# A change to a kernel

A Trainium2 kernel in raw Bass. Each change is traced through the code before it is run; then its result is given, and at the end why.

## The inputs

The reference program's inputs, by name, type and shape:

~~~text
x: float32 [16, 1024, 512]
ctx_768: float32 [16, 64, 384]
L0_xattn_Wq: float32 [512, 512]
L0_xattn_Wk: float32 [384, 512]
L0_xattn_Wv: float32 [384, 512]
L0_xattn_Wo: float32 [512, 512]
L0_xattn_bo: float32 [512]
L0_ffn_gate_w: bfloat16 [32, 512]
L0_ffn_bias: float32 [32]
L0_ffn_W1: bfloat16 [32, 512, 256]
L0_ffn_W3: bfloat16 [32, 512, 256]
L0_ffn_W2: bfloat16 [32, 256, 512]
L0_ffn_sw1: bfloat16 [256, 512]
L0_ffn_sw3: bfloat16 [256, 512]
L0_ffn_sw2: bfloat16 [512, 256]
~~~

## The kernel

This version passes the check below. Parts that the changes do not touch are left out, as marked.

~~~python
# ... lines 1 to 3 stand in the diff
F32 = mybir.dt.float32
F32R = mybir.dt.float32r
F16 = mybir.dt.float16
BF16 = mybir.dt.bfloat16
I32 = mybir.dt.int32
U32 = mybir.dt.uint32
ALU = mybir.AluOpType
ACT = mybir.ActivationFunctionType
AX = mybir.AxisListType
P = 128
B, S, D = 16, 1024, 512
SKV, DC = 64, 384
H, DH = 8, 64
KD, KC = D // P, DC // P
PAIRS = H // 2
E, TOP, CAP, I = 32, 4, 512, 256
TOKENS = B * S
TILES = TOKENS // P
GROUPS = TILES // 4
TPB = S // P
SLOTS = E * CAP
KI = I // P
ROW = D + E
PAD = CAP
EPS = 1e-5
# ... lines 29 to 42 stand in the diff
    return t if 0 <= t < TILES else None
# ... lines 44 to 49 left out
def roots_at(n):
    k = (n - ROOTS) // 2
    return k if (n - ROOTS) % 2 == 0 and 0 <= k < TILES // 2 + LATER else None
# ... lines 53 to 55 left out
def kv_job(n):
    for bp in range(PAIRB):
        for q in range(2):
# ... lines 59 to 64 stand in the diff
    if count > 0:
        eng.wait_ge(sem, count)
def build(nc, x, xT, ctxT, wqT, wk, wv, wo, bo, gateT, bias, w1, w3, w2, sw1T, sw3T, sw2T, out):
# ... lines 68 to 70 left out
def tokens_and_experts(nc, x, xT, ctxT, wqT, wk, wv, wo, bo, gateT, bias, w1, w3, w2, sw1T, sw3T, sw2T, out, x2aug, table):
    stack = ExitStack()
    with stack:
        ident = stack.enter_context(nc.sbuf_tensor("ident", [P, P], F32))
        memory = ExitStack()
        def sb(name, shape, dt):
            return memory.enter_context(nc.sbuf_tensor(name, shape, dt))
        def pb(name):
            return memory.enter_context(nc.psum_tensor(name, [P, 512], F32))
        def sem(name):
            return stack.enter_context(nc.semaphore(name))
        wqc = sb("wqc", [P, PAIRS, D], F32)
        wo_sb = sb("wo_sb", [P, PAIRS, D], F32)
        kbd = sb("kbd", [P, 2, PAIRS, P], F32)
        vbd = sb("vbd", [P, 2, PAIRS, P], F32)
        wk_sb = sb("wk_sb", [P, KC, H * DH], F32)
# ... lines 87 to 100 stand in the diff
        bo_parts = sb("bo_parts", [SKV, D], F32R)
        ctx_sb = sb("ctx_sb", [P, KC, 2, SKV], F32)
        xr = sb("xr", [P, 4 * XRING, D], F32)
        up_sb = sb("up_sb", [P, KD, 2 * I], BF16)
        down_sb = sb("down_sb", [P, KI, D], F32R)
        head0 = sb("head0", [SKV, P], F32R)
        gate_sb = sb("gate_sb", [P, KD, E], BF16)
# ... lines 108 to 114 stand in the diff
        rsum = sb("rsum", [P, H], F32)
        st1 = sb("st1", [P, 4, 6], F32)
        mv = sb("mv", [P, 2, 2, 2, 2], F32)
        nt = sb("nt", [P, 2, 4], F32)
# ... lines 119 to 124 stand in the diff
        best = sb("best", [P, 4, 8], F32)
        taken = sb("taken", [P, 4, E + TOP], F32)
        member = sb("member", [P, 4, E], BF16)
        before = sb("before", [P, E], BF16)
# ... lines 129 to 132 left out
        over = sb("over", [P, 4, E], F32)
# ... lines 134 to 138 left out
        tok = sb("tok", [P, TILES], I32)
        slot = sb("slot", [P, 2, 4, TOP], I32)
# ... lines 141 to 147 stand in the diff
        kv_ps = PREP_ps[:, :].rearrange("p (q b j) -> p q b j", q=PAIRS, b=2)
        wk_loaded, wv_loaded, wo_loaded, wq_loaded = sem("wk_loaded"), sem("wv_loaded"), sem("wo_loaded"), sem("wq_loaded")
        bo_loaded, ffn_loaded, down_loaded, fill_stored = sem("bo_loaded"), sem("ffn_loaded"), sem("down_loaded"), sem("fill_stored")
        zero_set, fill_set, const_set, ident_set = sem("zero_set"), sem("fill_set"), sem("const_set"), sem("ident_set")
# ... lines 152 to 154 left out
        fill = xr[:, 10, 0:SLOTS // P].bitcast(I32)
        down_raw = xr[:, 11, :].bitcast(BF16).rearrange("p (c d) -> p c d", c=KI)
# ... lines 157 to 177 stand in the diff
        g_done, u_done = sem("g_done"), sem("u_done")
        g_free, u_free = sem("g_free"), sem("u_free")
        th_done, ht_hi, ht_lo = sem("th_done"), sem("ht_hi"), sem("ht_lo")
        lexp_done, lexp_plus, score_done, biased_done = sem("lexp_done"), sem("lexp_plus"), sem("score_done"), sem("biased_done")
# ... lines 182 to 184 left out
        over_done, placed, spread, slots_ready = sem("over_done"), sem("placed"), sem("spread"), sem("slots_ready")
# ... lines 186 to 191 left out
        def prep_bank(b, j):
            if b:
                return PREP_ps
            return (PREP_ps, U_ps, G_ps, O_ps, U_ps, G_ps, O_ps, U_ps)[j]
# ... lines 196 to 198 left out
        def x_tile(t):
            return xr[:, t % (4 * XRING), :]
# ... lines 201 to 203 left out
        with nc.Block() as block:
            @block.sync
            def _(sp):
# ... lines 207 to 209 left out
                def load_tokens(g, k):
# ... lines 211 to 215 left out
                    if g == 3 and k == 0:
                        sp.wait_ge(bo_ready, 1)
# ... lines 218 to 226 stand in the diff
                    sp.dma_start(wqc[:, :, :], wqT.rearrange("(c p) d -> p c d", p=P)).then_inc(wq_loaded, 16)
                    for r in (0, 32):
                        sp.dma_start(bo_raw[r:r + 1], bo.rearrange("(a d) -> a d", a=1)).then_inc(bo_loaded, 16)
# ... lines 230 to 247 left out
                def step(n):
# ... lines 249 to 261 left out
                    g = group_at(n, W_STORE)
# ... lines 263 to 268 stand in the diff
                        sp.dma_start(x2_tiles[t][:, 0:D], x2[:, t % 2, :]).then_inc(x2_stored[t % 2], 16)
                        g, i = t // 4, t % 4
                        after(sp, u_done, g * 4 - 6)
                        for n_lo, part, turned in ((x2_hi, x2_h, x2t_h), (x2_lo, x2_l, x2t_l)):
                            sp.wait_ge(n_lo, t + 1)
                            sp.dma_start_transpose(turned[:, g % 2, :, i * P:(i + 1) * P], part[:, :]).then_inc(x2_turned, 16)
                    t = at(n, XT_LOAD)
# ... lines 276 to 282 stand in the diff
                for n in range(STEPS):
# ... lines 284 to 288 left out
            def _(pe):
                def scores(t):
                    b = t // TPB
                    if t % TPB == 0:
                        pe.wait_ge(prep_hi, b * 8 + 4)
# ... lines 294 to 305 stand in the diff
                def mix(t):
                    b = t // TPB
# ... lines 308 to 320 stand in the diff
                def logits(t):
# ... lines 322 to 344 left out
                def down_tile(bank, i):
                    m = 0
                    for c in range(KI):
                        for part in (ht_h, ht_l):
                            last = pe.matmul(bank[:, :], part[:, c, i * P:(i + 1) * P], down_sb[:, c, :],
                                             start=(m == 0), stop=(m == 2 * KI - 1))
# ... lines 351 to 356 stand in the diff
                    pe.matmul(rank_ps, earlier[:, :], member[:, :, :], start=True, stop=False)
# ... lines 358 to 364 stand in the diff
                def kv(n, bp, q):
                    w = (wk_sb, wv_sb)[q]
                    pe.wait_ge(ctx_loaded, bp * 32 + 32)
                    if bp == 0:
# ... lines 369 to 376 left out
                def prep_chunk(b, j):
# ... lines 378 to 388 left out
                    else:
                        p = j - KD
                        if b == 0 and p == 0:
                            pe.wait_ge(wo_loaded, 16)
                            pe.wait_ge(bo_ready, 1)
                            pe.wait_ge(head_set, 2)
                        last = pe.matmul(bank[:, :], vbd[:, b % 2, p, :], wo_sb[:, p, :], start=True, stop=(p > 0))
# ... lines 396 to 426 stand in the diff
                            after(pe, g_free, g * 4 + c)
# ... lines 428 to 447 left out
                    t = at(n, MIX)
                    if t is not None:
                        mix(t)
# ... lines 451 to 458 stand in the diff
                pe.wait_ge(u_free, GROUPS * 4)
                experts_tensor(pe)
            @block.scalar
            def _(act):
                def step(n):
                    if n == 2:
                        act.wait_ge(bo_loaded, 32)
                        act.wait_ge(head_set, 1)
                        act.activation(bo_parts[0:1, :], bo_raw[0:1], ACT.Copy).then_inc(bo_hi_set, 1)
                        act.activation(bo_parts[32:33, :], bo_raw[32:33], ACT.Copy).then_inc(bo_hi_set, 1)
# ... lines 469 to 484 stand in the diff
                        act.wait_ge(scaled, q + 1)
                        after(act, x2_lo, t - 1)
                        after(act, x2_stored[t % 2], t // 2 * 16)
                        act.activation(x2[:, t % 2, :], x_tile(t), ACT.Identity,
                                       bias=nb2[:, q % 2, t % 2:t % 2 + 1],
                                       scale=rs[:, (q + LATER) % 2, 1, t % 2:t % 2 + 1]).then_inc(x2_done, 1)
                        act.wait_ge(x2_done, t + 1)
                        after(act, x2_turned, t * 32)
# ... lines 493 to 525 stand in the diff
                            last = act.activation(dst[r, :, :, h * SKV:(h + 1) * SKV],
                                                  kv_ps[r].rearrange("p q b j -> p b q j"), ACT.Copy, scale=scale)
                        last.then_inc(kv_read, 1)
# ... lines 529 to 541 left out
                act.wait_ge(xt_lo, TILES)
                for r in range(2):
                    act.wait_ge(x2_stored[r], TILES // 2 * 16)
                    act.wait_ge(w_stored[r], GROUPS // 2 * 16)
# ... lines 546 to 551 stand in the diff
                def file(t, first, end):
                    if t is None:
                        return
                    g, i = t // 4, t % 4
# ... lines 556 to 562 stand in the diff
                        pool.indirect_dma_start(
                            table, bass.IndirectOffsetOnAxis(ap=slot[:, g % 2, i, q:q + 1], axis=0),
                            tok[:, t:t + 1], None, bounds_check=SLOTS - 1, oob_is_err=False).then_inc(scattered[g % 2], 16)
                def step(n):
                    for c in range(2):
                        g = group_at(n, FFN_UP + c + 1)
                        if g is not None:
# ... lines 570 to 572 left out
                            pool.tensor_tensor(ht_l[:, c, :], hid[:, :], ht_h[:, c, :].bitcast(F32),
                                               ALU.subtract).then_inc(ht_lo, 1)
                    file(at(n, TABLE), 0, 2)
# ... lines 576 to 583 stand in the diff
                    if t is not None:
                        pool.wait_ge(rsum_done, t + 1)
                        pool.tensor_tensor(prob[:, t % 2, :, :], prob[:, t % 2, :, :],
                                           rsum[:, :].unsqueeze(2).to_broadcast([P, H, SKV]), ALU.mult).then_inc(prob_done, 1)
# ... lines 588 to 592 left out
                pool.affine_select(out=ident[:, :], in_=ident[:, :], compare_op=ALU.not_equal, fill=1.0,
                                   base=0, pattern=[[-1, P]], channel_multiplier=1).then_inc(ident_set, 1)
                pool.iota(fill.rearrange("p (e c) -> p e c", e=E), [[0, E], [1, CAP // P]], base=TOKENS,
                          channel_multiplier=CAP // P).then_inc(fill_set, 1)
                pool.memset(earlier[:, :], 0.0).then_inc(const_set, 1)
                pool.wait_ge(const_set, 1)
# ... lines 599 to 608 stand in the diff
                    step(n)
                for r in range(2):
                    pool.wait_ge(scattered[r], GROUPS // 2 * 256)
                pool.wait_ge(o_done, TILES)
# ... lines 613 to 620 left out
            def _(dve):
                def roots(n, k):
                    m = roots_at(n)
                    if m is None:
                        return
                    r, later = m % 2, m - LATER
                    half, whole = nt[:, 1, :], nt[:, 0, :]
                    y = rs[:, r].rearrange("p w i -> p (w i)")
                    if k == 0:
                        if m < TILES // 2:
                            dve.wait_ge(agg1, 2 * m + 2)
                            after(dve, exp_done, 2 * m - 2)
                        if later >= 0:
                            dve.wait_ge(agg2, 2 * later + 2)
                            after(dve, x2_done, 2 * later - 2)
# ... lines 636 to 656 stand in the diff
                        dve.wait_ge(x_loaded[g % XRING][t % 4 // 2], (g // XRING) * 16 + 16)
                    after(dve, agg1, t - 3)
                    dve.bn_stats(st1[:, t % 4, :], x_tile(t)).then_inc(bn1, 1)
# ... lines 660 to 676 left out
                def hidden(g, c):
                    dve.wait_ge(u_done, g * 4 + c + 1)
                    dve.wait_ge(g_free, g * 4 + c + 1)
                    dve.tensor_tensor(hid[:, :], hid[:, :], U_ps[:, :], ALU.mult).then_inc(u_free, 1)
                def residual(g, j, bank, done, free):
# ... lines 682 to 690 stand in the diff
                    dve.reciprocal(score[:, :, :], lexp[:, :, :]).then_inc(score_done, 1)
# ... lines 692 to 728 left out
                def weigh_ops(g, k):
# ... lines 730 to 740 left out
                    else:
                        after(dve, w_stored[g % 2], (g // 2) * 16)
                        dve.tensor_tensor(wfull[:, g % 2], wm[:, :, :], wr[:, :].unsqueeze(2).to_broadcast([P, 4, E]),
# ... lines 744 to 750 stand in the diff
                                      ALU.is_ge).then_inc(over_done, 1)
                def slot_rank(g):
                    dve.wait_ge(over_done, g + 1)
                    dve.scalar_tensor_tensor(place[:, :, :], over[:, :, :], -SKIP, rank_ps, ALU.mult,
# ... lines 755 to 762 stand in the diff
                    dve.sem_inc(passed, 1)
                    for i in range(4):
                        dve.max(slot_f[:, i, :], over[:, i, :]).then_inc(spread, 1)
                def slot_list(g):
                    dve.wait_ge(spread, g * 4 + 4)
                    after(dve, scattered[g % 2], (g // 2) * 256)
                    dve.tensor_scalar(slot[:, g % 2, :, :], slot_f[:, :, 0:TOP], -1.0, TOPSLOT, ALU.mult,
                                      ALU.add).then_inc(slots_ready, 1)
                def step(n):
# ... lines 772 to 796 stand in the diff
                    if slots is not None:
                        slot_spread(slots)
                    if s4 is not None:
# ... lines 800 to 839 stand in the diff
                        dve.wait_ge(sum_done, s8 + 1)
                        after(dve, prob_done, s8)
                        dve.reciprocal(rsum[:, :], sums[:, :]).then_inc(rsum_done, 1)
                    if s10 is not None:
# ... lines 844 to 865 stand in the diff
# ... lines 866 to 889 left out
                for c in range(PAIRS):
                    dve.tensor_scalar(wqc[:, c, :], wqc[:, c, :], mean_q[:, c:c + 1], None,
# ... lines 892 to 897 stand in the diff
                    step(n)
                dve.wait_ge(u_done, GROUPS * 4)
                dve.wait_ge(o_done, TILES)
# ... lines 901 to 910 left out
TURNED = 3
# ... lines 912 to 915 left out
def experts(nc, stack, ident, w1, w3, w2, out, x2aug, table):
    def sb(name, shape, dt):
        return stack.enter_context(nc.sbuf_tensor(name, shape, dt))
    def pb(name):
        return stack.enter_context(nc.psum_tensor(name, [P, 512], F32))
    def sem(name):
        return stack.enter_context(nc.semaphore(f"experts_{name}"))
# ... lines 923 to 932 left out
    the = sb("the", [P, 2, CAP], F32)
# ... lines 934 to 1171 left out
~~~

## The check

Each version is built for the chip and then run in the instruction-level simulator with its race detector on. The run must end, and the outputs must be finite and agree with the reference within bounds. A version can fail by a data race, a semaphore race, a deadlock, NaN or inf, wrong values, a read of memory that it has not written, or a refusal by the build. The simulator fills memory that was never written with NaN and refuses most reads of bytes that still belong to an earlier tile.

## Change 1, to the kernel above

~~~diff
--- before.py
+++ after.py
@@ -1,3 +1,4 @@
+import math
 from contextlib import ExitStack
 import concourse.bass as bass
 from concourse import mybir
@@ -29,14 +30,18 @@
 SKIP = float(1 << 20)
 TOPSLOT = float(1 << 22)
 ABSENT, TAKEN = -3.0e38, 3.0e38
-MAGIC = 1597463007.0
+LN2 = math.log(2.0)
+GUESS_SCALE, GUESS_BIAS = -0.5 * LN2 / 2.0 ** 23, 0.5 * LN2 * (127.0 - 0.0435)
+CENTRE = 1.0 + 1.7e-4
+EXPONENT = 0x7F800000
+P_SCALE, M_TOP = 2.0 ** 12, 2.0 ** 14
 XRING = 5
 PAIRB = B // 2
 X_LOAD, LN1_STATS, ROOTS, XT_LOAD, XT_SPLIT, SCORES, MIX, X1 = 2, 4, 6, 6, 7, 8, 9, 10
 X2, LOGITS, FFN_UP, FFN_DOWN = 13, 14, 17, 19
 ROUTE, MEMBERS, SLOTS_AT, WEIGHTS, OUT, W_STORE, TABLE = 17, 18, 19, 20, 20, 21, 20
 STEPS = TILES - 4 + TABLE + 4
-NEWTON = 12
+NEWTON = 7
 LATER = 3
 def at(n, lag):
     t = n - lag
@@ -59,6 +64,11 @@
             if n == max(16 * bp - 1, 0) + 4 * q:
                 return bp, q
     return None, None
+def bound_job(n):
+    for bp in range(PAIRB):
+        if n == max(16 * bp - 1, 0) + 4 + (bp > 0):
+            return bp
+    return None
 def kv_jobs_until(n):
     return sum(kv_job(m)[0] is not None for m in range(n + 1))
 def after(eng, sem, count):
@@ -87,14 +97,16 @@
         wv_sb = sb("wv_sb", [P, KC, H * DH], F32)
         a_h = sb("a_h", [P, 2, KD, D], F32R)
         a_l = sb("a_l", [P, 2, KD, D], F32R)
-        m_h = sb("m_h", [P, 2, PAIRS, D], F32R)
-        m_l = sb("m_l", [P, 2, PAIRS, D], F32R)
+        m_h = sb("m_h", [P, 2, PAIRS, D], F16)
+        m_l = sb("m_l", [P, 2, PAIRS, D], F16)
         prob = sb("prob", [P, 2, H, SKV], F32)
-        pt_h = sb("pt_h", [P, PAIRS * P], F32R)
-        pt_l = sb("pt_l", [P, PAIRS * P], F32R)
-        xt = sb("xt", [P, KD, P], F32)
+        p_h = sb("p_h", [P, D], F16)
+        p_l = sb("p_l", [P, D], F16)
+        pt_h = sb("pt_h", [P, 2, PAIRS, P], F16)
+        pt_l = sb("pt_l", [P, 2, PAIRS, P], F16)
+        xt = sb("xt", [P, 2, KD, P], F32)
         xt_h = sb("xt_h", [P, 2, KD, P], F32R)
-        xt_l = sb("xt_l", [P, KD, P], F32R)
+        xt_l = sb("xt_l", [P, 2, KD, P], F32R)
         x2 = sb("x2", [P, 2, D], F32)
         x2_h = sb("x2_h", [P, D], F16)
         x2_l = sb("x2_l", [P, D], F16)
@@ -108,7 +120,7 @@
         bias_sb = sb("bias_sb", [P, E], F32)
         earlier = sb("earlier", [P, P], BF16)
         ones = sb("ones", [P, P], BF16)
-        first_slot = sb("first_slot", [1, E], BF16)
+        first_slot = sb("first_slot", [2, E], BF16)
         end_slot = sb("end_slot", [P, E], F32)
         top_s = sb("top_s", [P, H], F32)
         sums = sb("sums", [P, H], F32)
@@ -119,6 +131,15 @@
         rs = sb("rs", [P, 2, 2, 2], F32)
         st2 = sb("st2", [P, 4, 6], F32)
         nb2 = sb("nb2", [P, 2, 2], F32)
+        guess_bias = sb("guess_bias", [P, 1], F32)
+        ones_f = sb("ones_f", [P, P], F32)
+        wo_max = sb("wo_max", [P, 1], F32)
+        bo_max = sb("bo_max", [P, 1], F32)
+        v_max = sb("v_max", [P, 1], F32)
+        bound = sb("bound", [P, 1], F32)
+        power = sb("power", [P, 2], F32)
+        m_scale = sb("m_scale", [P, 2], F32)
+        o_scale = sb("o_scale", [P, 2], F32)
         lexp = sb("lexp", [P, 4, E], F32)
         score = sb("score", [P, 4, E], F32)
         biased = sb("biased", [P, 4, E + TOP], F32)
@@ -141,7 +162,7 @@
         slot_f = sb("slot_f", [P, 4, 8], F32)
         wfull = sb("wfull", [P, 2, 4, E], F32)
         place = taken[:, :, 0:E]
-        S_ps, TP_ps, O_ps, TX_ps = pb("S_ps"), pb("TP_ps"), pb("O_ps"), pb("TX_ps")
+        S_ps, O_ps, BOUND_ps = [pb("S_ps0"), pb("S_ps1")], pb("O_ps"), pb("BOUND_ps")
         PREP_ps, R_ps, G_ps, U_ps = pb("PREP_ps"), pb("R_ps"), pb("G_ps"), pb("U_ps")
         logit_ps = R_ps[:, 0:4 * E].rearrange("p (i e) -> p i e", i=4)
         rank_ps = R_ps[:, 4 * E:8 * E].rearrange("p (i e) -> p i e", i=4)
@@ -157,21 +178,23 @@
         bo_raw = xr[0:33, 12, :]
         mean_q = xr[:, 13, 0:PAIRS]
         x_loaded = [[sem(f"x_loaded{g}_{k}") for k in range(2)] for g in range(XRING)]
-        xt_loaded = sem("xt_loaded")
+        xt_loaded = [sem(f"xt_loaded{r}") for r in range(2)]
         ctx_loaded = sem("ctx_loaded")
         out_stored = [[sem(f"out_stored{g}_{k}") for k in range(2)] for g in range(XRING)]
         x2_stored = [sem(f"x2_stored{g}") for g in range(2)]
         w_stored = [sem(f"w_stored{g}") for g in range(2)]
         scattered = [sem(f"scattered{g}") for g in range(2)]
         xt_hi, xt_lo = sem("xt_hi"), sem("xt_lo")
-        scores_done, probs_t_done, o_done = sem("scores_done"), sem("probs_t_done"), sem("o_done")
+        scores_done, p_turned, o_done = sem("scores_done"), sem("p_turned"), sem("o_done")
         x2_turned, logits_done = sem("x2_turned"), sem("logits_done")
         max_done, below_done, sum_done, rsum_done = sem("max_done"), sem("below_done"), sem("sum_done"), sem("rsum_done")
-        exp_done, pt_hi, x2_done, x2_hi = sem("exp_done"), sem("pt_hi"), sem("x2_done"), sem("x2_hi")
+        exp_done, p_hi, x2_done, x2_hi = sem("exp_done"), sem("p_hi"), sem("x2_done"), sem("x2_hi")
         prob_done = sem("prob_done")
-        pt_lo, x1_done, x2_lo = sem("pt_lo"), sem("x1_done"), sem("x2_lo")
+        p_lo, x1_done, x2_lo = sem("p_lo"), sem("x1_done"), sem("x2_lo")
         bn1, agg1, bn2, agg2 = sem("bn1"), sem("agg1"), sem("bn2"), sem("agg2")
-        mv_set, root = sem("mv_set"), sem("root")
+        mv_set, root, guessed = sem("mv_set"), sem("root"), sem("guessed")
+        maxima, v_max_done, bound_set, bound_done, scale_step = (sem("maxima"), sem("v_max_done"), sem("bound_set"),
+                                                                 sem("bound_done"), sem("scale_step"))
         scaled = sem("scaled")
         kv_done, kv_read = sem("kv_done"), sem("kv_read")
         prep_done, prep_hi, prep_lo = sem("prep_done"), sem("prep_hi"), sem("prep_lo")
@@ -218,9 +241,9 @@
                         sp.wait_ge(wq_ready, PAIRS)
                     sp.dma_start(x_pair(g, k), x_pairs[2 * g + k]).then_inc(x_loaded[r][k], 16)
                 def load_turned(t):
-                    after(sp, xt_hi, t)
-                    after(sp, xt_lo, t)
-                    sp.dma_start(xt[:, :, :], xT[t]).then_inc(xt_loaded, 16)
+                    after(sp, xt_hi, t - 1)
+                    after(sp, xt_lo, t - 1)
+                    sp.dma_start(xt[:, t % 2, :, :], xT[t]).then_inc(xt_loaded[t % 2], 16)
                 def set_up():
                     load_context(0)
                     sp.dma_start(wk_sb[:, :, :], wk.rearrange("(c p) d -> p c d", p=P)).then_inc(wk_loaded, 16)
@@ -263,6 +286,12 @@
                     if g is not None:
                         sp.wait_ge(w_ready, g + 1)
                         sp.dma_start(w_groups[g][:, :, D:ROW], wfull[:, g % 2]).then_inc(w_stored[g % 2], 16)
+                    t = at(n, MIX)
+                    if t is not None:
+                        after(sp, o_done, t - 1)
+                        for split, part, turned in ((p_hi, p_h, pt_h), (p_lo, p_l, pt_l)):
+                            sp.wait_ge(split, t + 1)
+                            sp.dma_start_transpose(turned[:, t % 2, :, :], part[:, :]).then_inc(p_turned, 16)
                     t = at(n, X2)
                     if t is not None:
                         sp.wait_ge(x2_done, t + 1)
@@ -276,7 +305,7 @@
                     if t:
                         load_turned(t)
                     for e in range(4):
-                        if n == TILES + 1 + 2 * e:
+                        if n == TILES + 8 + 2 * e:
                             sp.wait_ge(prep_done, B * 8)
                             load_weights(sp, e)
                 set_up()
@@ -294,12 +323,12 @@
                         pe.wait_ge(prep_lo, b * 8 + 4)
                     pe.wait_ge(xt_hi, t + 1)
                     pe.wait_ge(xt_lo, t + 1)
-                    after(pe, exp_done, t)
+                    after(pe, exp_done, t - 1)
                     m = 0
-                    high = xt_h[:, t % 2, :, :]
+                    high, low = xt_h[:, t % 2, :, :], xt_l[:, t % 2, :, :]
                     for kc in range(KD):
-                        for left, right in ((high, a_h), (high, a_l), (xt_l, a_h)):
-                            last = pe.matmul(S_ps[:, :], left[:, kc, :], right[:, b % 2, kc, :],
+                        for left, right in ((high, a_h), (high, a_l), (low, a_h)):
+                            last = pe.matmul(S_ps[t % 2][:, :], left[:, kc, :], right[:, b % 2, kc, :],
                                              start=(m == 0), stop=(m == 3 * KD - 1))
                             m += 1
                     last.then_inc(scores_done, 1)
@@ -308,13 +337,12 @@
                     if t % TPB == 0:
                         pe.wait_ge(prep_hi, b * 8 + 8)
                         pe.wait_ge(prep_lo, b * 8 + 8)
-                    pe.wait_ge(pt_hi, t + 1)
-                    pe.wait_ge(pt_lo, t + 1)
+                    pe.wait_ge(p_turned, t * 32 + 32)
                     after(pe, x1_done, t)
                     m = 0
                     for p in range(PAIRS):
                         for left, right in ((pt_h, m_h), (pt_h, m_l), (pt_l, m_h)):
-                            last = pe.matmul(O_ps[:, :], left[:, p * P:(p + 1) * P], right[:, b % 2, p, :],
+                            last = pe.matmul(O_ps[:, :], left[:, t % 2, p, :], right[:, b % 2, p, :],
                                              start=(m == 0), stop=(m == 3 * PAIRS - 1))
                             m += 1
                     last.then_inc(o_done, 1)
@@ -351,6 +379,8 @@
                             m += 1
                     return last
                 def rank(g):
+                    if g == 0:
+                        pe.wait_ge(const_set, 9)
                     pe.wait_ge(member_done, g + 1)
                     after(pe, counted, 2 * g)
                     after(pe, rank_read, g)
@@ -358,7 +388,7 @@
                     for i in range(3):
                         pe.matmul(rank_ps[:, i + 1:4, :], ones[:, :],
                                   member[:, i:i + 1, :].to_broadcast([P, 3 - i, E]), start=False, stop=False)
-                    pe.matmul(rank_ps, ones[0:1, :], first_slot[:, :].unsqueeze(1).to_broadcast([1, 4, E]),
+                    pe.matmul(rank_ps, ones[0:2, :], first_slot[:, :].unsqueeze(1).to_broadcast([2, 4, E]),
                               start=False, stop=False)
                     pe.matmul(rank_ps, ones[:, :], before[:, :].unsqueeze(1).to_broadcast([P, 4, E]),
                               start=False, stop=True).then_inc(rank_done, 1)
@@ -396,31 +426,25 @@
                         if p == 0:
                             last = pe.matmul(bank[:, :], head0[:, :], bo_parts[:, :], start=False, stop=True)
                     last.then_inc(prep_done, 1)
-                def turn_probs(t):
-                    if t == 0:
-                        pe.wait_ge(ident_set, 2)
-                        pe.wait_ge(const_set, 5)
-                    pe.wait_ge(prob_done, t + 1)
-                    after(pe, pt_hi, t)
-                    after(pe, pt_lo, t)
-                    for p in range(PAIRS):
-                        last = pe.transpose(TP_ps[:, p * P:(p + 1) * P],
-                                            prob[:, t % 2, 2 * p:2 * p + 2, :].rearrange("p h j -> p (h j)"),
-                                            ident[:, :])
-                    last.then_inc(probs_t_done, 1)
+                def bound_sum(bp):
+                    if bp == 0:
+                        pe.wait_ge(const_set, 9)
+                    pe.wait_ge(bound_set, bp + 1)
+                    after(pe, scale_step, bp * 5)
+                    pe.matmul(BOUND_ps[:, 0:1], ones_f[:, :], bound[:, :], start=True, stop=True).then_inc(bound_done, 1)
                 def step(n):
                     t = at(n, SCORES)
                     if t is not None:
                         scores(t)
-                    t = at(n, MIX)
-                    if t is not None:
-                        turn_probs(t)
                     t = at(n, LOGITS)
                     if t is not None:
                         logits(t)
                     bp, q = kv_job(n)
                     if bp is not None:
                         kv(n, bp, q)
+                    bp = bound_job(n - 1)
+                    if bp is not None:
+                        bound_sum(bp)
                     for c in range(2):
                         g = group_at(n, FFN_UP + c)
                         if g is not None:
@@ -451,8 +475,8 @@
                 for n in range(STEPS):
                     step(n)
                 pe.wait_ge(exp_done, TILES)
-                pe.wait_ge(pt_lo, TILES)
                 pe.wait_ge(x1_done, TILES)
+                pe.wait_ge(scale_step, PAIRB * 5)
                 pe.wait_ge(prep_lo, B * 8)
                 pe.wait_ge(rank_read, GROUPS)
                 pe.wait_ge(g_free, GROUPS * 4)
@@ -469,16 +493,23 @@
                     if n == SCORES + 1:
                         act.wait_ge(down_loaded, 16)
                         act.activation(down_sb[:, :, :], down_raw, ACT.Copy).then_inc(down_ready, 1)
+                    t = at(n, MIX)
+                    if t is not None:
+                        act.wait_ge(prob_done, t + 1)
+                        after(act, p_turned, t * 32)
+                        act.activation(p_h[:, :], prob[:, t % 2, :, :].rearrange("p h j -> p (h j)"), ACT.Copy,
+                                       scale=P_SCALE).then_inc(p_hi, 1)
                     b, j = chunk_at(n, 2)
                     if b is not None:
                         act.wait_ge(prep_done, b * 8 + j + 1)
                         if j < KD:
                             after(act, scores_done, b * TPB - TPB)
-                            dst = a_h[:, b % 2, j, :]
+                            act.activation(a_h[:, b % 2, j, :], prep_bank(b, j)[:, :], ACT.Copy).then_inc(prep_hi, 1)
                         else:
                             after(act, o_done, b * TPB - TPB)
-                            dst = m_h[:, b % 2, j - KD, :]
-                        act.activation(dst, prep_bank(b, j)[:, :], ACT.Copy).then_inc(prep_hi, 1)
+                            act.wait_ge(scale_step, b // 2 * 5 + 4)
+                            act.activation(m_h[:, b % 2, j - KD, :], prep_bank(b, j)[:, :], ACT.Identity,
+                                           scale=m_scale[:, b // 2 % 2:b // 2 % 2 + 1]).then_inc(prep_hi, 1)
                     t = at(n, X2)
                     if t is not None:
                         q = t // 2
@@ -493,33 +524,39 @@
                         act.activation(x2_h[:, :], x2[:, t % 2, :], ACT.Copy).then_inc(x2_hi, 1)
                     t = at(n, XT_SPLIT)
                     if t is not None:
-                        act.wait_ge(xt_loaded, t * 16 + 16)
+                        act.wait_ge(xt_loaded[t % 2], t // 2 * 16 + 16)
                         after(act, scores_done, t - 1)
-                        act.activation(xt_h[:, t % 2, :, :], xt[:, :, :], ACT.Copy).then_inc(xt_hi, 1)
-                    t = at(n, MIX)
-                    if t is not None:
-                        act.wait_ge(probs_t_done, t + 1)
-                        after(act, o_done, t)
-                        act.activation(pt_h[:, :], TP_ps[:, :], ACT.Copy).then_inc(pt_hi, 1)
+                        act.activation(xt_h[:, t % 2, :, :], xt[:, t % 2, :, :], ACT.Copy).then_inc(xt_hi, 1)
+                    m = roots_at(n)
+                    if m is not None:
+                        if m == 0:
+                            act.wait_ge(const_set, 9)
+                        act.wait_ge(root, m * NEWTON + 1)
+                        act.activation(rs[:, m % 2].rearrange("p w i -> p (w i)"), nt[:, 0, :].bitcast(I32), ACT.Exp,
+                                       bias=guess_bias[:, :], scale=GUESS_SCALE).then_inc(guessed, 1)
                     t = at(n, SCORES)
                     if t is not None:
                         q = t // 2
                         act.wait_ge(below_done, t + 1)
                         act.wait_ge(root, (q + 1) * NEWTON)
-                        after(act, probs_t_done, t - 1)
-                        act.activation(prob[:, t % 2, :, :], S_ps[:, :].rearrange("p (h j) -> p h j", h=H), ACT.Exp,
+                        after(act, p_lo, t - 1)
+                        act.activation(prob[:, t % 2, :, :], S_ps[t % 2][:, :].rearrange("p (h j) -> p h j", h=H), ACT.Exp,
                                        scale=rs[:, q % 2, 0, t % 2:t % 2 + 1]).then_inc(exp_done, 1)
                     g = group_at(n, ROUTE)
                     if g is not None:
                         act.wait_ge(logits_done, g * 4 + 4)
                         after(act, score_done, g)
                         act.activation(lexp[:, :, :], logit_ps, ACT.Exp, scale=-1.0).then_inc(lexp_done, 1)
+                        act.wait_ge(lexp_done, g + 1)
+                        act.activation(lexp[:, :, :], lexp[:, :, :], ACT.Identity, bias=1.0).then_inc(lexp_plus, 1)
                     bp, q = kv_job(n)
                     if bp is not None:
                         if bp == 0:
                             act.wait_ge(zero_set, 3)
                         act.wait_ge(kv_done, bp * 2 + q + 1)
                         after(act, prep_done, bp * 16 - (4 if q == 0 else 0))
+                        if q == 1:
+                            after(act, v_max_done, bp)
                         dst, scale = ((kbd, DH ** -0.5), (vbd, 1.0))[q]
                         for h in range(2):
                             r = slice(h * DH, (h + 1) * DH)
@@ -546,6 +583,7 @@
                 for r in range(XRING):
                     for k in range(2):
                         act.wait_ge(out_stored[r][k], len(range(r, GROUPS, XRING)) * 16)
+                act.wait_ge(ident_set, 2)
                 experts_scalar(act)
             @block.gpsimd
             def _(pool):
@@ -556,7 +594,7 @@
                     if i == 0 and first == 0:
                         if g == 0:
                             pool.wait_ge(fill_stored, (2 * PAD // P + 1) * 16)
-                            pool.wait_ge(const_set, 7)
+                            pool.wait_ge(const_set, 11)
                         pool.wait_ge(slots_ready, g + 1)
                         pool.sem_inc(passed, 1)
                     for q in range(first, end):
@@ -576,8 +614,8 @@
                     t = at(n, XT_SPLIT)
                     if t is not None:
                         pool.wait_ge(xt_hi, t + 1)
-                        after(pool, scores_done, t)
-                        pool.tensor_tensor(xt_l[:, :, :], xt[:, :, :], xt_h[:, t % 2, :, :].bitcast(F32),
+                        after(pool, scores_done, t - 1)
+                        pool.tensor_tensor(xt_l[:, t % 2, :, :], xt[:, t % 2, :, :], xt_h[:, t % 2, :, :].bitcast(F32),
                                            ALU.subtract).then_inc(xt_lo, 1)
                     file(at(n, TABLE), 2, TOP)
                     t = at(n, SCORES)
@@ -599,10 +637,15 @@
                 pool.affine_select(out=earlier[:, :], in_=earlier[:, :], compare_op=ALU.is_ge, fill=1.0,
                                    base=0, pattern=[[-1, P]], channel_multiplier=1).then_inc(const_set, 1)
                 pool.memset(ones[:, :], 1.0).then_inc(const_set, 1)
-                pool.iota(first_slot[:, :], [[CAP, E]], base=0, channel_multiplier=0,
+                pool.memset(first_slot[:, :], -TOPSLOT).then_inc(const_set, 1)
+                pool.wait_ge(const_set, 4)
+                pool.iota(first_slot[0:1, :], [[CAP, E]], base=0, channel_multiplier=0,
                           allow_small_or_imprecise_dtypes=True).then_inc(const_set, 1)
                 pool.memset(before[:, :], 0.0).then_inc(const_set, 1)
-                pool.iota(end_slot[:, :], [[CAP, E]], base=CAP, channel_multiplier=0,
+                pool.memset(guess_bias[:, :], GUESS_BIAS).then_inc(const_set, 1)
+                pool.memset(ones_f[:, :], 1.0).then_inc(const_set, 1)
+                pool.memset(bo_max[:, :], 0.0).then_inc(const_set, 1)
+                pool.iota(end_slot[:, :], [[CAP, E]], base=int(CAP - TOPSLOT), channel_multiplier=0,
                           allow_small_or_imprecise_dtypes=True).then_inc(const_set, 1)
                 pool.iota(tok[:, :], [[P, TILES]], base=0, channel_multiplier=1).then_inc(const_set, 1)
                 for n in range(STEPS):
@@ -636,21 +679,53 @@
                     if k < NEWTON:
                         after(dve, root, m * NEWTON + k)
                     if k == 0:
+                        after(dve, guessed, m)
                         dve.tensor_scalar(whole, mv[:, r, :, :, 1].rearrange("p w i -> p (w i)"), EPS, None, ALU.add).then_inc(root, 1)
-                    elif k == 1:
-                        dve.tensor_scalar(half.bitcast(I32), whole.bitcast(I32), 1, None, ALU.logical_shift_right).then_inc(root, 1)
-                    elif k == 2:
-                        dve.tensor_scalar(y.bitcast(I32), half.bitcast(I32), -1.0, MAGIC, ALU.mult, ALU.add).then_inc(root, 1)
-                    elif k < NEWTON and k % 3 == 0:
+                    elif k < NEWTON and k % 3 == 1:
+                        dve.wait_ge(guessed, m + 1)
                         dve.tensor_tensor(half, y, y, ALU.mult).then_inc(root, 1)
-                    elif k < NEWTON and k % 3 == 1:
-                        dve.scalar_tensor_tensor(half, half, -0.5, whole, ALU.mult, ALU.mult).then_inc(root, 1)
+                    elif k < NEWTON and k % 3 == 2:
+                        dve.scalar_tensor_tensor(half, half, -0.5 * (CENTRE if k < 4 else 1.0), whole, ALU.mult,
+                                                 ALU.mult).then_inc(root, 1)
                     elif k < NEWTON:
-                        dve.scalar_tensor_tensor(y, half, 1.5, y, ALU.add, ALU.mult).then_inc(root, 1)
+                        dve.scalar_tensor_tensor(y, half, 1.5 * (CENTRE if k < 4 else 1.0), y, ALU.add,
+                                                 ALU.mult).then_inc(root, 1)
                     elif later >= 0:
                         dve.wait_ge(root, (m + 1) * NEWTON)
                         dve.scalar_tensor_tensor(nb2[:, later % 2, :], mv[:, r, 1, :, 0], -1.0, rs[:, r, 1, :], ALU.mult,
                                                  ALU.mult).then_inc(scaled, 1)
+                def v_bound(bp):
+                    dve.wait_ge(kv_read, bp * 2 + 2)
+                    after(dve, bound_set, bp)
+                    dve.tensor_reduce(v_max[:, :], vbd[:, :, :, :].rearrange("p b q j -> p (b q j)"), AX.X, ALU.max,
+                                      apply_absolute_value=True).then_inc(v_max_done, 1)
+                    if bp == 0:
+                        dve.wait_ge(const_set, 9)
+                        dve.wait_ge(wo_loaded, 16)
+                        dve.tensor_reduce(wo_max[:, :], wo_sb[:, :, :].rearrange("p q d -> p (q d)"), AX.X, ALU.max,
+                                          apply_absolute_value=True).then_inc(maxima, 1)
+                    dve.wait_ge(v_max_done, bp + 1)
+                    dve.wait_ge(maxima, 2)
+                    after(dve, bound_done, bp)
+                    dve.scalar_tensor_tensor(bound[:, :], v_max[:, :], wo_max[:, :], bo_max[:, :], ALU.mult,
+                                             ALU.add).then_inc(bound_set, 1)
+                def scales(bp):
+                    r, k = slice(bp % 2, bp % 2 + 1), bp * 5
+                    tiles = bp * 2 * TPB
+                    dve.wait_ge(bound_done, bp + 1)
+                    after(dve, prep_hi, (bp - 1) * 16)
+                    after(dve, prep_lo, (bp - 1) * 16)
+                    after(dve, x1_done, tiles - 2 * TPB)
+                    dve.tensor_scalar(power[:, 0:1], BOUND_ps[:, 0:1], 2.0 ** -90, None, ALU.max).then_inc(scale_step, 1)
+                    dve.wait_ge(scale_step, k + 1)
+                    dve.tensor_scalar(power[:, 0:1].bitcast(I32), power[:, 0:1].bitcast(I32), EXPONENT, None,
+                                      ALU.bitwise_and).then_inc(scale_step, 1)
+                    dve.wait_ge(scale_step, k + 2)
+                    dve.reciprocal(power[:, 1:2], power[:, 0:1]).then_inc(scale_step, 1)
+                    dve.wait_ge(scale_step, k + 3)
+                    dve.tensor_scalar(m_scale[:, r], power[:, 1:2], M_TOP, None, ALU.mult).then_inc(scale_step, 1)
+                    dve.tensor_scalar(o_scale[:, r], power[:, 0:1], 1.0 / (M_TOP * P_SCALE), None,
+                                      ALU.mult).then_inc(scale_step, 1)
                 def stats1(t):
                     g = t // 4
                     if t % 2 == 0:
@@ -682,9 +757,6 @@
                     o = x_tile(g * 4 + 2 * j + (1 if bank is U_ps else 0))
                     dve.wait_ge(done, g * 4 + 3 + j)
                     dve.scalar_tensor_tensor(o, bank[:, :], 0.5, o, ALU.mult, ALU.add).then_inc(free, 1)
-                def route_scores(g):
-                    dve.wait_ge(lexp_done, g + 1)
-                    dve.tensor_scalar(lexp[:, :, :], lexp[:, :, :], 1.0, None, ALU.add).then_inc(lexp_plus, 1)
                 def route_sigmoid(g):
                     dve.wait_ge(lexp_plus, g + 1)
                     after(dve, weigh, g * 4)
@@ -744,7 +816,7 @@
                                           ALU.mult).then_inc(w_ready, 1)
                 def slot_over(g):
                     if g == 0:
-                        dve.wait_ge(const_set, 7)
+                        dve.wait_ge(const_set, 11)
                     dve.wait_ge(rank_done, g + 1)
                     after(dve, spread, g * 4)
                     dve.tensor_tensor(over[:, :, :], rank_ps, end_slot[:, :].unsqueeze(1).to_broadcast([P, 4, E]),
@@ -755,8 +827,7 @@
                                              ALU.subtract).then_inc(rank_read, 1)
                 def slot_place(g):
                     dve.wait_ge(rank_read, g + 1)
-                    dve.scalar_tensor_tensor(over[:, :, :], place[:, :, :], TOPSLOT, member[:, :, :], ALU.add,
-                                             ALU.mult).then_inc(placed, 1)
+                    dve.tensor_tensor(over[:, :, :], place[:, :, :], member[:, :, :], ALU.mult).then_inc(placed, 1)
                 def slot_spread(g):
                     dve.wait_ge(placed, g + 1)
                     after(dve, slots_ready, g)
@@ -772,25 +843,36 @@
                     s4, s8, s9, s10, s13 = at(n, LN1_STATS), at(n, SCORES), at(n, MIX), at(n, X1), at(n, X2)
                     early, members = group_at(n, ROUTE), group_at(n, MEMBERS)
                     slots, weights = group_at(n, SLOTS_AT), group_at(n, WEIGHTS)
-                    heads = S_ps[:, :].rearrange("p (h j) -> p h j", h=H)
+                    heads = S_ps[n % 2][:, :].rearrange("p (h j) -> p h j", h=H)
                     up = [group_at(n, FFN_UP + c) for c in range(2)]
                     down = [group_at(n, FFN_DOWN + j) for j in range(2)]
                     if s10 is not None:
                         dve.wait_ge(o_done, s10 + 1)
-                        dve.tensor_tensor(x_tile(s10), x_tile(s10), O_ps[:, :], ALU.add).then_inc(x1_done, 1)
+                        c = s10 // (2 * TPB)
+                        dve.wait_ge(scale_step, c * 5 + 5)
+                        dve.scalar_tensor_tensor(x_tile(s10), O_ps[:, :], o_scale[:, c % 2:c % 2 + 1], x_tile(s10),
+                                                 ALU.mult, ALU.add).then_inc(x1_done, 1)
                     roots(n, 0)
                     if members is not None:
                         route_mark(members)
                         route_count(members)
                     if slots is not None:
                         slot_place(slots)
+                    if s9 is not None:
+                        dve.wait_ge(p_hi, s9 + 1)
+                        after(dve, p_turned, s9 * 32)
+                        dve.scalar_tensor_tensor(p_l[:, :], prob[:, s9 % 2, :, :].rearrange("p h j -> p (h j)"), P_SCALE,
+                                                 p_h[:, :], ALU.mult, ALU.subtract).then_inc(p_lo, 1)
                     b, j = chunk_at(n, 2)
                     if b is not None:
                         dve.wait_ge(prep_hi, b * 8 + j + 1)
-                        hi, lo = (a_h, a_l) if j < KD else (m_h, m_l)
-                        dve.tensor_tensor(lo[:, b % 2, j % KD, :], prep_bank(b, j)[:, :], hi[:, b % 2, j % KD, :].bitcast(F32),
-                                          ALU.subtract).then_inc(prep_lo, 1)
-                    roots(n, 1)
+                        if j < KD:
+                            dve.tensor_tensor(a_l[:, b % 2, j, :], prep_bank(b, j)[:, :], a_h[:, b % 2, j, :].bitcast(F32),
+                                              ALU.subtract).then_inc(prep_lo, 1)
+                        else:
+                            dve.scalar_tensor_tensor(m_l[:, b % 2, j - KD, :], prep_bank(b, j)[:, :],
+                                                     m_scale[:, b // 2 % 2:b // 2 % 2 + 1], m_h[:, b % 2, j - KD, :],
+                                                     ALU.mult, ALU.subtract).then_inc(prep_lo, 1)
                     if members is not None:
                         route_before(members)
                         route_member(members)
@@ -800,40 +882,41 @@
                         stats1(s4)
                     if slots is not None:
                         slot_list(slots)
-                    roots(n, 2)
                     if s13 is not None:
                         dve.wait_ge(x2_hi, s13 + 1)
                         after(dve, x2_turned, s13 * 32)
                         dve.tensor_tensor(x2_l[:, :], x2[:, s13 % 2, :], x2_h[:, :], ALU.subtract).then_inc(x2_lo, 1)
                     if weights is not None:
                         weigh_ops(weights, 0)
-                    roots(n, 3)
                     if s8 is not None:
                         dve.wait_ge(scores_done, s8 + 1)
                         dve.tensor_reduce(top_s[:, :], heads, AX.X, ALU.max).then_inc(max_done, 1)
                     if weights is not None:
                         weigh_ops(weights, 1)
-                    roots(n, 4)
+                    roots(n, 1)
                     if s8 is not None:
                         dve.wait_ge(max_done, s8 + 1)
                         dve.tensor_tensor(heads, heads, top_s[:, :].unsqueeze(2).to_broadcast([P, H, SKV]),
                                           ALU.subtract).then_inc(below_done, 1)
                     if weights is not None:
                         weigh_ops(weights, 2)
-                    roots(n, 5)
-                    if s9 is not None:
-                        dve.wait_ge(pt_hi, s9 + 1)
-                        dve.tensor_tensor(pt_l[:, :], TP_ps[:, :], pt_h[:, :].bitcast(F32), ALU.subtract).then_inc(pt_lo, 1)
-                    roots(n, 6)
+                    roots(n, 2)
+                    roots(n, 3)
                     if s4 is not None:
                         aggregate1(s4)
                     if weights is not None:
                         weigh_ops(weights, 3)
-                    roots(n, 7)
+                    roots(n, 4)
                     if s8 is not None:
                         dve.wait_ge(exp_done, s8 + 1)
                         dve.tensor_reduce(sums[:, :], prob[:, s8 % 2, :, :], AX.X, ALU.add).then_inc(sum_done, 1)
-                    roots(n, 8)
+                    roots(n, 5)
+                    bp = bound_job(n)
+                    if bp is not None:
+                        v_bound(bp)
+                    bp = bound_job(n - 1)
+                    if bp is not None:
+                        scales(bp)
                     if weights is not None:
                         weigh_ops(weights, 4)
                     if s8 is not None:
@@ -844,22 +927,18 @@
                         dve.wait_ge(x1_done, s10 + 1)
                         after(dve, agg2, s10 - 3)
                         dve.bn_stats(st2[:, s10 % 4, :], x_tile(s10)).then_inc(bn2, 1)
-                    roots(n, 9)
-                    if early is not None:
-                        route_scores(early)
+                    roots(n, 6)
                     for c in range(2):
                         if up[c] is not None:
                             gate(up[c], c)
-                    roots(n, 10)
+                    roots(n, NEWTON)
                     for j in range(2):
                         if down[j] is not None:
                             residual(down[j], j, G_ps, g_done, g_free)
-                    roots(n, 11)
                     if early is not None:
                         route_sigmoid(early)
                     if s10 is not None:
                         aggregate2(s10)
-                    roots(n, 12)
                     if early is not None:
                         route_bias(early)
                     for c in range(2):
@@ -892,6 +971,11 @@
                                       ALU.subtract).then_inc(wq_ready, 1)
                 for n in range(STEPS):
                     if n == 3:
+                        dve.wait_ge(const_set, 9)
+                        dve.wait_ge(bo_loaded, 32)
+                        dve.tensor_reduce(bo_max[0:1, :], bo_raw[0:1, :], AX.X, ALU.max,
+                                          apply_absolute_value=True).then_inc(maxima, 1)
+                        dve.wait_ge(maxima, 1)
                         dve.wait_ge(bo_hi_set, 2)
                         dve.tensor_tensor(bo_parts[32:33, :], bo_raw[32:33], bo_parts[32:33, :].bitcast(F32),
                                           ALU.subtract).then_inc(bo_ready, 1)
~~~

### Trace

1. Hunks in order.
- Constants: `NEWTON` 12 to 7, guess, scale and mask constants, `bound_job`.
- SBUF: `m_h/m_l` become F16, new `p_h/p_l`, `pt_h/pt_l` F16 with two slots, `xt/xt_l` with two slots, `first_slot` [2,E], nine small tensors.
- PSUM: `TP_ps`, `TX_ps` out; `S_ps` doubled, `BOUND_ps` in.
- Semaphores: `xt_loaded` per parity; `p_turned`, `p_hi`, `p_lo`, `guessed`, `maxima`, `v_max_done`, `bound_set`, `bound_done`, `scale_step`.
- SP: `load_turned` lag, two probability transposes per tile, weights from `TILES + 8`.
- PE: scores, mix, rank constant, `bound_sum`; `turn_probs` gone.
- ACT: `p_h`, scaled `m_h`, root guess, `lexp` plus one, v guard, `ident_set` wait.
- Pool: `xt_l` slots, constants, `const_set` 11.
- DVE: Newton, `v_bound`, `scales`, x1 scaling, `p_l`, `m_l`, slot arithmetic.

2. Space. The PSUM banks are S0, S1, O, BOUND, PREP, R, G, U: eight. In SBUF, `m_h/m_l` shrink from 32 to 16 KiB per partition. `p_h/p_l/pt_h/pt_l` total 6 KiB against 4, and `xt/xt_l` grow 4 KiB. The net falls by about 10 KiB.

3. `const_set` order: earlier 1, 2; ones 3; first_slot memset 4; a wait for 4; iota 5; before 6; guess_bias 7; ones_f 8; bo_max 9; end_slot 10; tok 11. Waits of 9 cover everything up to `bo_max`, and 11 covers `end_slot` and `tok`. The removed PE wait of 5 protected `earlier`, `ones` and `before`; `rank(0)` now has `pe.wait_ge(const_set, 9)`. DVE waits for 9 at n == 3.

4. The removed block also held `ident_set, 2`. Before `experts_scalar`, ACT now has `act.wait_ge(ident_set, 2)`. How the experts read `ident` is left out, so whether PE reads it without an ACT product cannot be seen.

5. Does the slot shift keep its values? Row 0 gives 512e, at most 15872, a multiple of 512 needing 5 bits; row 1 gives -2^22. Both are exact in BF16, and sums below 2^23 are exact in FP32. `end_slot` is 512e + 512 - 2^22, so the comparison is unchanged. `place` is -SKIP*over - rank, which already contains +2^22. Multiplying by `member` gives the old value.

6. Transposes. For tile t ACT waits `p_turned` >= 32t before `p_h`, and DVE waits the same before `p_l`. Tile 0: two DMAs, PE waits 32. Tile 1: no transpose can issue before 32 arrived, because `p_hi` 2 follows that wait. Tile 127: PE waits 4096. Since a DMA completes in 16 partial increments, the danger is another DMA filling the count. Only the two of tile t are in flight and PE waits for both full counts, which closes it. `pt[t % 2]` is rewritten after `o_done >= t-1`, so mix t-2 has ended. All printed transposes issue from SP, one stream, so the two-stream corruption the Trainium skill warns of on its DMA page does not arise.

7. Shapes: `turned[:, t%2, :, :]` is [128,4,128] F16, like the existing x2 form. The mix reads `left[:, t % 2, p, :]` as [128,128] with F16 `right`; both operands match.

8. `prob` slots: exp of t waits `p_lo >= t-1`, so the DVE read of t-2 is over, and that read itself waited for `p_hi`. `S_ps[t%2]`: PE waits `exp_done >= t-1`, so exp t-2 finished. DVE uses `n % 2` with n = t + 8, the same parity.

9. `xt`: load t waits `xt_hi` and `xt_lo` >= t-1, freeing slot t-2. ACT waits `t // 2 * 16 + 16` on that parity: 16, 16, 32 for t = 0, 1, 2. `xt_l` waits `scores_done >= t-1`. These counts agree.

10. Roots. k = 0 writes `whole` and increments to 7m+1; ACT waits for that and writes `rs[m%2]`. k = 1 waits `guessed` m+1; k = 1..3 and 4..6 are two Newton passes; k = 7 waits 7(m+1). Rewriting `whole` waits `guessed >= m`. Is `rs[m%2]` still being read? k = 0 waited `exp_done >= 2m-2` and `x2_done >= 2m-8`, exactly the users of m-2. The guess is 2^(-0.5(bits/2^23 - 127 + 0.0435)), about 1.5% off. One pass leaves about 3.4e-4 one-sided, centred to 1.7e-4, and the second leaves about 4e-8. Values stay good.

11. Bound. `bo_max[0:1]` is reduced after memset (9) and `bo_loaded` 32, and `maxima` 1 is awaited before `bo_ready`, which gates reuse of `bo_raw`. For bp = 0, kv V is at n = 4, `v_bound` at 4, `bound_sum` and `scales` at 5. For bp = 1: 19, 20, 21; for bp = 7: 115, 116, 117. `vbd` is rewritten only after `v_max_done >= bp`.

12. `scales` steps: each in-place RAW has a wait, k+1, k+2, k+3. The m_scale write is step 4 and o_scale step 5. ACT waits `b//2*5+4`; x1 waits `c*5+5`; `m_l` on DVE follows `prep_hi`, which follows ACT's wait. Slot reuse for bp = 2 waits `prep_hi`, `prep_lo` 16 and `x1_done` 16, covering bp = 0.

13. Can this deadlock? DVE step n takes `m_l` before `scales` in that step. ACT's first m chunk of an even batch must therefore lie after step 16bp+5. `chunk_at` is left out. The kv waits (`prep_done` 12 at n = 15, 16 at n = 19) fit one chunk per step, with PE chunk 8b+j near step 8b+j+1. ACT's lag 2 then puts chunk 4 at steps 6, 22, 38, each one after `scales`. That is consistent, though not printed.

14. Magnitude: the ones product sums v_max*wo_max + bo_max over partitions, bounding m. Masking leaves 2^e with bound < 2^(e+1), so scaled m < 2^15, below the F16 maximum. Probabilities reach 4096. `o_scale` is 2^e/2^26, undoing both. The floor 2^-90 keeps the reciprocal finite. `EXPONENT` is the raw integer pattern on an I32 view, as the Trainium skill says for bit-vector immediates.

15. Operand legality: DVE reads at most one PSUM tensor in each new operation; pointer scalars are [P,1] FP32. Pool touches only SBUF. The ACT int32 input and immediate `bias=1.0` depend on the builder; the Trainium skill describes immediate biases as allowed.

16. Later weight loads wait `prep_done` 128. The new DVE reads of `vbd` and `wo_sb` precede `bound_set` 8, which PE awaits at step 117, before its last chunk on the fitted schedule. This too is ordered.

17. Weighing: no fault follows from the printed lines. The riskiest new access is the transposed `pt` slot read by PE, closed by `pe.wait_ge(p_turned, t * 32 + 32)` together with ACT's wait for `t * 32`. What remains open is `chunk_at` and the experts' use of `ident`. The forecast is a pass.

Verdict before the run: it passes the check (chance of passing: 75 in 100).

### Result

The version passed the check.

## Why change 1 passed

A near version failed with a semaphore race:

~~~text
SemaphoreRace: SP (I-84) increments semaphore 128:xt_loaded from 32 to 48 and is not ordered after Activation (I-13535)'s wait for it >= 32, which can be met by SP (I-81) (incremented it to 32) and also by this update: on hardware the wait may pass after either.
~~~

From that version to this one:

~~~diff
--- before.py
+++ after.py
@@ -179,5 +179,5 @@
         mean_q = xr[:, 13, 0:PAIRS]
         x_loaded = [[sem(f"x_loaded{g}_{k}") for k in range(2)] for g in range(XRING)]
-        xt_loaded = sem("xt_loaded")
+        xt_loaded = [sem(f"xt_loaded{r}") for r in range(2)]
         ctx_loaded = sem("ctx_loaded")
         out_stored = [[sem(f"out_stored{g}_{k}") for k in range(2)] for g in range(XRING)]
@@ -244,5 +244,5 @@
                     after(sp, xt_hi, t - 1)
                     after(sp, xt_lo, t - 1)
-                    sp.dma_start(xt[:, t % 2, :, :], xT[t]).then_inc(xt_loaded, 16)
+                    sp.dma_start(xt[:, t % 2, :, :], xT[t]).then_inc(xt_loaded[t % 2], 16)
                 def set_up():
                     load_context(0)
@@ -525,5 +525,5 @@
                     t = at(n, XT_SPLIT)
                     if t is not None:
-                        act.wait_ge(xt_loaded, t * 16 + 16)
+                        act.wait_ge(xt_loaded[t % 2], t // 2 * 16 + 16)
                         after(act, scores_done, t - 1)
                         act.activation(xt_h[:, t % 2, :, :], xt[:, t % 2, :, :], ACT.Copy).then_inc(xt_hi, 1)
~~~

The near version breaks at the double-buffered `xt`. `load_turned(t)` now waits only `after(sp, xt_hi, t - 1)` and the same on `xt_lo`, so loads t-1 and t can be in flight together.

With one `xt_loaded`, load 1 takes it from 16 to 32 and load 2 from 32 to 48. Load 2 needs only the split of tile 0, so nothing orders it after load 1's increments or after Activation's wait for 32, which belongs to tile 1. The message names that pair: SP (I-84) against the wait that SP (I-81) was to meet.

In the version that passes, `.then_inc(xt_loaded[t % 2], 16)` puts tiles 1 and 2 on different semaphores, and ACT waits `t // 2 * 16 + 16`. Load t+2, the next on the same semaphore, needs `xt_hi` >= t+1. ACT produces that only after its wait for load t, so each semaphore has one load in flight.

The message gives the ordering rule. The Trainium skill's DMA page gives the chip side: a DMA's 16 increments arrive separately, and two DMAs sharing a semaphore can satisfy a wait early. Stale `xt` in the near version is thus possible on a chip; it was not run there. Before the change, load t waited for `xt_hi` >= t, which protected the single semaphore.

The trace in hindsight. The forecast was right. Step 9 decides it only in part: it has the right waits and the counts 16, 16, 32, but closes with "These counts agree" and never asks whether two loads could feed one semaphore. Step 6 asks exactly that for `p_turned` and closes it.



Step 13 rests on the left-out `chunk_at` and guesses steps 6, 22 and 38; step 16 uses the same fitted schedule. Step 4 rests on the unseen use of `ident` in the experts, and step 15 left the int32 ACT input and `bias=1.0` to the builder. The result settles these doubts for the check; the chip was not run.

To carry over. When a DMA destination goes from one slot to two and the load's waits are relaxed by one tile, check that each completion semaphore whose waits count one load at a time still has only one load in flight: the next increment must be ordered after the wait for the previous load or after that load's full increment, not merely after the slot is free.
